# A change to a kernel

A Trainium2 kernel in raw Bass. Each change is traced through the code before it is run; then its result is given, and at the end why.

## The inputs

From the reference program:

~~~python
kernel_name = 'mk_perceiver_d2_seqx_r4_6875f8'
~~~

The reference program's inputs, by name, type and shape:

~~~text
x: float32 [2, 256, 256]
ctx_1024: float32 [2, 4096, 256]
L0_xattn_Wq: float32 [256, 512]
L0_xattn_Wk: float32 [256, 512]
L0_xattn_Wv: float32 [256, 512]
L0_xattn_Wo: float32 [512, 256]
L0_xattn_bo: float32 [256]
L0_attn_wq: float32 [256, 256]
L0_attn_wk: float32 [256, 256]
L0_attn_wv: float32 [256, 256]
L0_attn_wgq: float32 [256, 128]
L0_attn_wgk: float32 [256, 128]
L0_attn_wgv: float32 [256, 128]
L0_attn_r_out_w: float32 [128, 256]
L0_attn_gate_local_w: float32 [16, 16]
L0_attn_gate_remote_w: float32 [16, 16]
L0_attn_w_out: float32 [256, 256]
L0_ffn_gate_w: float32 [256, 8]
L0_ffn_w1: float32 [8, 256, 1024]
L0_ffn_b1: float32 [8, 1024]
L0_ffn_w2: float32 [8, 1024, 256]
L0_ffn_b2: float32 [8, 256]
L1_xattn_wq: float32 [256, 256]
L1_xattn_bq: float32 [256]
L1_xattn_wk: float32 [256, 256]
L1_xattn_bk: float32 [256]
L1_xattn_wv: float32 [256, 256]
L1_xattn_bv: float32 [256]
L1_xattn_wo: float32 [256, 256]
L1_xattn_bo: float32 [256]
L1_attn_w: float32 [256]
L1_attn_u: float32 [256]
L1_attn_mix_k: float32 [256]
L1_attn_mix_v: float32 [256]
L1_attn_mix_r: float32 [256]
L1_attn_Wk: float32 [256, 256]
L1_attn_Wv: float32 [256, 256]
L1_attn_Wr: float32 [256, 256]
L1_attn_Wo: float32 [256, 256]
L1_ffn_Wr: float32 [8, 256]
L1_ffn_W1: float32 [8, 256, 1024]
L1_ffn_W2: float32 [8, 1024, 256]
~~~

## The kernel

This version passes the check below. Parts that the changes do not touch are left out, as marked.

~~~python
import numpy as np
import concourse.bass as bass
from concourse import mybir
from contextlib import ExitStack
F32 = mybir.dt.float32
F32R = mybir.dt.float32r
U32 = mybir.dt.uint32
ALU = mybir.AluOpType
ACT = mybir.ActivationFunctionType
AX = mybir.AxisListType
B, S, D = 2, 256, 256
TOK = B * S
TT = TOK // 128
# ... lines 14 to 16 left out
KT = CHUNK // 128
# ... lines 18 to 36 left out
def perceiver(nc, ins, out, upto=6):
    ctx = ExitStack()
    with ctx:
# ... lines 40 to 50 left out
        x = sb("x", [128, TT, D])
# ... lines 52 to 62 left out
        c_in = sb("c_in", [128, KT, D])
# ... lines 64 to 72 left out
        bias = sb("bias", [128, 16])
        row = sb("row", [1, 256])
        bank = [ctx.enter_context(nc.psum_tensor(f"bank{i}", [128, 512], F32)) for i in (0, 1)]
# ... lines 76 to 84 left out
        CA = {c.layer: phase(f"ca{c.layer}", "w w0 whl qp q wo wop op res bias" + (" wT wTc pad clear" if c.layer else "")) for c in (X0, X1)}
# ... lines 86 to 90 left out
            def n(self, key, count):
                return count + self.base[key]
        POOL_HEADS, DVE_HEADS = (0, 1, 2, 4, 6, 7), (3, 5)
        def summed(i, h):
            key, mine = ("acc", POOL_HEADS) if h in POOL_HEADS else ("accd", DVE_HEADS)
            return key, (i * len(mine) + mine.index(h) + 1) * KT
        def max_counts(c, b):
            return dict(qh=c.heads, qhh=2 * c.groups, ql=c.heads, ctx=16 * NCH, tr=2 * NCH, ch=2 * NCH, cl=2 * NCH,
                        kp=c.tiles * NCH, kev=c.tiles * NCH, s=c.heads * NCH, red=c.heads * NCH,
                        m=1, mt=1, mr=1, md=16 if c.layer == 0 else 128)
        def att_counts(c, b):
            own = (dict(z=1, acc=len(POOL_HEADS) * KT * NCH, accd=len(DVE_HEADS) * KT * NCH, osb=0) if c.layer == 0
                   else dict(z=1 - b, acc=0, accd=0, osb=2))
            return dict(ctx=16 * NCH, tr=2 * NCH, ch=2 * NCH, cl=2 * NCH, vp=KT * NCH, v=KT * NCH, khi=c.groups * NCH,
# ... lines 105 to 107 left out
        signals = dict(qh="dve", qhh="act", ql="dve", ctx="sp", tr="pe", ch="act", cl="dve", kp="pe", kev="act", s="pe",
                       red="dve", m="dve", mt="pe", mr="act", md="act", z="pool", vp="pe", v="dve", khi="dve", kl="dve", kone="act",
                       p="act", pfree="pe", acc="pool", accd="dve", d="pe", rd="dve", o="dve", osb="act")
        def once(name, looped, rest=""):
            sems = {k: sem(f"{name}_{k}") for k in (*looped, *rest.split())}
            for k, e in looped.items():
                ahead[e].append(sems[k])
            return Phase(sems, {k: int(k in looped) for k in sems})
# ... lines 116 to 118 left out
        def runs(name, counts):
# ... lines 120 to 122 left out
            for c in (X0, X1):
                for b in range(B):
                    credit = {"s": c.hpt} if name == "max" else {"s": c.ups, **(dict(
                        acc=len(POOL_HEADS) * KT, accd=len(DVE_HEADS) * KT) if c.layer == 0 else {})}
# ... lines 127 to 130 left out
        ln_counts = dict(var=1, std=1, xn=TT, tr=1, xT=2)
# ... lines 132 to 172 left out
        la_GV = arena[:, 6976:7248].rearrange("p (b h d) -> p b h d", b=B, h=NHG)
        la_q = arena[:, 7248:9296].rearrange("p (h q) -> p h q", h=NHL)
        la_gq = arena[:, 9296:10320].rearrange("p (h q) -> p h q", h=NHG)
        la_S = arena[:, 10320:14416].rearrange("p (h k) -> p h k", h=NHL)
        la_PT = arena[:, 14416:18512]
        la_mask = arena[:, 18512:18768]
        la_lmask = arena[:, 18768:18896].rearrange("p (u n) -> p u n", u=2)
        la_m = arena[:, 18896:18920]
        la_r = arena[:, 18920:18944]
        la_rs = arena[:, 18944:18960]
        la_cb, la_cT = arena[:, 18992:19248], arena[:, 19248:19504]
        la_rq, la_rqT = arena[:, 19504:19632], arena[:, 19632:19760]
        la_xp = arena[:, 19760:20272].rearrange("p (f b c n) -> p f b c n", f=2, b=B, c=2)
        la_xs = qT[:, 0, 0:256].rearrange("p (f n) -> p f n", f=2)
        la_LS = P[:, 2, 0:512].rearrange("p (h n) -> p h n", h=NHG)
        la_LPT = P[:, 2, 512:1024]
        la_G = P[:, 3, 0:64].rearrange("p (f h) -> p f h", f=2)
        la_gcol = bias[:, 0:4].rearrange("p (f w) -> p f w", f=2)
        la_keys = [1 if t % 2 == 0 else 2 for t in range(TT)]
        la_bufs = [NHL * k * 128 // 1024 for k in la_keys]
        la_quads = [NHL * k // 4 + 1 for k in la_keys]
        def upto_t(counts, t):
            return sum(counts[:t])
# ... lines 196 to 202 stand in the diff
        top8 = arena[:, 48:80].rearrange("p (t e) -> p t e", t=TT)
        idx8 = arena[:, 80:112].bitcast(U32).rearrange("p (t e) -> p t e", t=TT)
        idxf = arena[:, 112:144].rearrange("p (t e) -> p t e", t=TT)
        tw = arena[:, 144:152].rearrange("p (k t) -> p k t", k=2)
        comb = arena[:, 152:184].rearrange("p (t e) -> p t e", t=TT)
        ohtmp = arena[:, 184:248].rearrange("p (k t e) -> p k t e", k=2, t=TT)
        rank_e = arena[:, 248:280].rearrange("p (t e) -> p t e", t=TT)
        rank = arena[:, 280:288].rearrange("p (k t) -> p k t", k=2)
        tot = arena[:, 288:296]
        incl = arena[:, 296:304]
        combT = arena[0:8, 512:1024]
        b2sb = arena[0:8, 1024:1280]
        b1n = arena[0:64, 1280:1408]
        b1T = arena[:, 1408:1472]
        wr_nat = arena[0:8, 1472:1728]
        w1raw = arena[:, 2048:4096].rearrange("p (f n) -> p f n", f=2)
        w2raw = arena[:, 4096:6144].rearrange("p (k n) -> p k n", k=FM)
        h32 = arena[:, 6144:10240].rearrange("p (m t) -> p m t", m=FM)
        w1_hi, w1_lo = (w_split[:, 2 * n:2 * n + 2, :] for n in range(2))
        w2_hi, w2_lo = (q_lm[:, 8 * n:8 * n + 8, :] for n in range(2))
        h_hi = q_hi[:].rearrange("p h q -> p (h q)").rearrange("p (m t) -> p m t", m=FM)
        h_lo = q_hh[:].rearrange("p h q -> p (h q)").rearrange("p (m t) -> p m t", m=FM)
        rw = {k: sem("rw_" + k) for k in "w v we tr trc mx pj ev sr a a2 o out res".split()}
# ... lines 226 to 233 left out
        rw_vec = bias[:, 0:10].rearrange("p (n f) -> p n f", n=5)
        rw_wexp = bias[:, 10:12]
# ... lines 236 to 238 left out
        cw2 = arena[:, 4096:6144].rearrange("p (k n) -> p k n", k=FM)
        PA = arena[:, 6144:10240].rearrange("p (t s) -> p t s", t=TT)
        PW = arena[:, 10240:14336].rearrange("p (t s) -> p t s", t=TT)
        PWT = arena[:, 14336:18432].rearrange("p (e t) -> p e t", e=E)
        Ptmp = arena[:, 18432:20480].rearrange("p (n s) -> p n s", n=2)
        permT = qT[:, :, :].rearrange("p a t -> p (a t)").rearrange("p (f s) -> p f s", f=2)
        hT = c_in[:, :, :].rearrange("p a t -> p (a t)").rearrange("p (m s) -> p m s", m=FM)
        yS = V[:, :, :].rearrange("p a t -> p (a t)").rearrange("p (e d) -> p e d", e=E)
        iota_s = P[:, 2, :]
        before = P[:, 3, 0:128]
        @program.sync
        def _(sp):
            signal_ahead(sp, "sp")
            sp.dma_start(x[:], ins["x"].rearrange("b (u p) d -> p (b u) d", p=128)).then_inc(x_in, 16)
            def cross(c, stage):
                a = CA[c.layer]
                if c.layer == 0:
                    for n, w in enumerate(("Wq", "Wk", "Wv")):
                        sp.dma_start(w_raw[:, n], ins[f"L0_xattn_{w}"].rearrange("(f p) n -> p f n", p=128)).then_inc(a["w"], 16)
                    sp.dma_start(row[0:1, 0:D], ins["L0_xattn_bo"].rearrange("(a n) -> a n", a=1)).then_inc(a["bias"], 16)
                else:
                    sp.wait_ge(stage_done, BLOCK_ENGINES * stage)
                    for n, w in enumerate(("wq", "wk", "wv")):
                        sp.dma_start(w_nat[:, n], ins[f"L1_xattn_{w}"].rearrange("(o p) n -> p o n", p=128)).then_inc(a["w"], 16)
                    sp.dma_start(wo_nat, ins["L1_xattn_wo"].rearrange("(o p) n -> p o n", p=128)).then_inc(a["w"], 16)
                    sp.dma_start(row[0:1, 0:D], ins["L1_xattn_bo"].rearrange("(a n) -> a n", a=1)).then_inc(a["bias"], 16)
                    for n, w in enumerate(("bq", "bk")):
                        for f in range(2):
                            sp.dma_start(bias[:, 2 * n + f:2 * n + f + 1],
                                         ins[f"L1_xattn_{w}"][128 * f:128 * f + 128].rearrange("(p a) -> p a", a=1)).then_inc(a["bias"], 16)
                    sp.wait_ge(a["pad"], 1)
                    for g in range(4):
                        for j in range(4):
                            h = 4 * g + j
                            sp.dma_start(bias[32 * j:32 * j + 16, 4 + g:5 + g],
                                         ins["L1_xattn_bv"][16 * h:16 * h + 16].rearrange("(p a) -> p a", a=1)).then_inc(a["bias"], 16)
                for b in range(B):
                    chunks = ins["ctx_1024"][b].rearrange("(c k p) d -> c p k d", k=KT, p=128)
                    m, t = MAXP[c.layer, b], ATT[c.layer, b]
                    for ph in (m, t):
# ... lines 279 to 284 left out
                        with sp.Fori(0, NCH) as i:
                            sp.wait_ge(ph["tr"], ph.n("tr", 2 * i))
                            sp.dma_start(c_in[:], chunks[bass.ds(i, 1), :, :, :].rearrange("a p k d -> p (a k) d")).then_inc(ph["ctx"], 16)
                    if b == 1 and c.layer == 0:
                        sp.wait_ge(MAXP[0, 1]["ql"], MAXP[0, 1].n("ql", c.heads))
                        sp.dma_start(wout, ins["L0_xattn_Wo"].rearrange("(k p) n -> p k n", p=128)).then_inc(a["wo"], 16)
            def stage_free(n):
                sp.wait_ge(stage_done, BLOCK_ENGINES * n)
            def local_attention():
                stage_free(1)
                for n, w in enumerate(("wq", "wk", "wv")):
                    sp.dma_start(la_wqkv[:, n], ins[f"L0_attn_{w}"].rearrange("(f p) n -> p f n", p=128)).then_inc(la["w"], 16)
                for n, w in enumerate(("wgq", "wgk", "wgv")):
                    sp.dma_start(la_wg[:, n], ins[f"L0_attn_{w}"].rearrange("(f p) n -> p f n", p=128)).then_inc(la["w"], 16)
                sp.dma_start(la_rout, ins["L0_attn_r_out_w"]).then_inc(la["w"], 16)
                sp.dma_start(la_wout, ins["L0_attn_w_out"].rearrange("(f p) n -> p f n", p=128)).then_inc(la["w"], 16)
                for n, w in enumerate(("gate_local_w", "gate_remote_w")):
                    for f in range(2):
                        sp.dma_start(la_gcol[:, f, n:n + 1],
                                     ins[f"L0_attn_{w}"][8 * f:8 * f + 8, :].rearrange("h (d a) -> (h d) a", a=1)).then_inc(la["w"], 16)
            def dense_mixture():
                stage_free(2)
                sp.dma_start(gate_w, ins["L0_ffn_gate_w"].rearrange("(f p) e -> p f e", p=128)).then_inc(gm["w"], 16)
                sp.dma_start(b2sb, ins["L0_ffn_b2"]).then_inc(gm["w"], 16)
                sp.dma_start(b1n, ins["L0_ffn_b1"].rearrange("e (m p) -> (e m) p", p=128)).then_inc(gm["w"], 16)
                w1d = ins["L0_ffn_w1"].rearrange("e (f p) n -> e p f n", p=128)
                w2d = ins["L0_ffn_w2"].rearrange("e (k p) n -> e p k n", p=128)
                with sp.Fori(0, E) as e:
# ... lines 313 to 319 stand in the diff
                    sp.dma_start(rw_nat[:, n], ins[f"L1_attn_{w}"].rearrange("(o p) n -> p o n", p=128)).then_inc(rw["w"], 16)
                for n, w in enumerate(("w", "u", "mix_k", "mix_v", "mix_r")):
                    for f in range(2):
                        sp.dma_start(rw_vec[:, n, f:f + 1], ins[f"L1_attn_{w}"][128 * f:128 * f + 128].rearrange("(p a) -> p a", a=1)).then_inc(rw["v"], 16)
            def chunk_mixture():
                stage_free(5)
                sp.dma_start(wr_nat, ins["L1_ffn_Wr"]).then_inc(cm["wr"], 16)
                w1d = ins["L1_ffn_W1"].rearrange("e (f p) n -> e p f n", p=128)
                w2d = ins["L1_ffn_W2"].rearrange("e (k p) n -> e p k n", p=128)
                with sp.Fori(0, E) as e:
                    sp.wait_ge(cm["h"], cm.n("h", FM * e))
                    sp.dma_start(cw1, w1d[bass.ds(e, 1)].rearrange("a p f n -> p (a f) n")).then_inc(cm["w"], 16)
                    sp.wait_ge(cm["y"], cm.n("y", e))
                    sp.dma_start(cw2, w2d[bass.ds(e, 1)].rearrange("a p k n -> p (a k) n")).then_inc(cm["w2"], 16)
            cross(X0, 0)
            if upto >= 2: local_attention()
            if upto >= 3: dense_mixture()
            if upto >= 4: cross(X1, 3)
            if upto >= 5: rwkv()
            if upto >= 6: chunk_mixture()
            sp.wait_ge(stage_done, BLOCK_ENGINES * upto)
            sp.dma_start(out.rearrange("b (u p) d -> p (b u) d", p=128), x[:]).then_inc(out_stored, 16)
            sp.wait_ge(out_stored, 16)
        @program.gpsimd
        def _(pool):
# ... lines 345 to 372 left out
            def cross(c, stage):
                for b in range(B):
                    t = ATT[c.layer, b]
                    if c.layer == 0:
                        if b == 1:
                            pool.wait_ge(ATT[0, 0]["d"], ATT[0, 0].n("d", 1))
                        pool.sem_inc(t["acc"], len(POOL_HEADS) * KT)
# ... lines 380 to 393 left out
                    with pool.Fori(0, NCH) as i:
                        for u in POOL_HEADS:
                            pool.wait_ge(t["p"], t.n("p", i * 8 + u + 1))
                            for k in range(KT):
                                pool.wait_ge(t["acc"], t.n("acc", summed(i, u)[1] - KT + k))
                                pool.tensor_tensor(acc_p[:, u, :], acc_p[:, u, :],
                                                   P[:, u % 4, k * S:(k + 1) * S], ALU.add).then_inc(t["acc"], 1)
# ... lines 401 to 437 left out
        def _(act):
# ... lines 439 to 443 left out
            def layer_norm(n):
# ... lines 445 to 448 left out
                act.activation(xnT[:, 0, :], bank[0][:], ACT.Copy).then_inc(ln["xT"], 1)
            def context_high(c, ph, f, i, dst):
                act.wait_ge(ph["tr"], ph.n("tr", 2 * i + f + 1))
                act.activation(c_hi[:, f, :], dst[:], ACT.Copy).then_inc(ph["ch"], 1)
            def cross(c, stage):
                a = CA[c.layer]
                if c.layer == 0:
                    act.wait_ge(a["w"], 48)
                    srcs = [w_raw[:, 1], w_raw[:, 2]]
                    for n, (src, hi) in enumerate(zip(srcs, (wk_hi, wv_hi))):
                        act.activation(hi, src, ACT.Copy).then_inc(a["w0"], 1)
                else:
                    for n in range(3):
                        act.wait_ge(a["wT"], n + 1)
                        pt = bank[n % 2]
                        if n == 0:
                            act.activation(w_raw[:, 0, 0, :], pt[:], ACT.Copy).then_inc(a["wTc"], 1)
                        else:
                            hi = (wk_hi, wv_hi)[n - 1]
                            act.activation(hi[:, :, 0:256], pt[:].rearrange("p (f n) -> p f n", f=2), ACT.Copy).then_inc(a["w0"], 1)
                for b in range(B):
                    m, t = MAXP[c.layer, b], ATT[c.layer, b]
                    for h0 in range(0, c.heads, c.hpg):
# ... lines 472 to 478 left out
                        for dst in (slice(0, 64), slice(64, 128)) if c.layer == 0 else (block(g, 0), block(g, 2)):
                            act.activation(q_hh[dst, h0:h0 + c.hpg, :],
                                           q_hi[r:r + c.rows, h0:h0 + c.hpg, :].bitcast(F32), ACT.Copy).then_inc(m["qhh"], 1)
# ... lines 482 to 487 left out
                    def keep(i, tiles):
                        for n in tiles:
# ... lines 490 to 492 left out
                            dst = Kst[c.layer][:, n, bass.ts(i, CHUNK)]
                            if c.layer == 0:
                                act.activation(dst, src, ACT.Copy)
                                act.activation(k_max[n % 2][:], src, ACT.Copy).then_inc(m["kev"], 1)
                            else:
                                act.activation(dst, src, ACT.Identity, bias=bias[:, 2 + n:3 + n])
                                act.activation(k_max[n % 2][:], src, ACT.Identity, bias=bias[:, 2 + n:3 + n]).then_inc(m["kev"], 1)
# ... lines 500 to 506 left out
                    with act.Fori(0, NCH - 1) as i:
# ... lines 508 to 510 left out
                    act.activation(shift[0:2 * c.heads, :], bank[0][0:2 * c.heads, 0:128], ACT.Copy).then_inc(m["mr"], 1)
# ... lines 512 to 520 left out
                    def keys(i, g):
                        tile, r = hidden_of(c, g)
                        act.activation(k_h1[g % 2][0:64, :], Kst[0][r:r + 64, tile, bass.ts(i, CHUNK)], ACT.Copy).then_inc(t["kone"], 1)
# ... lines 524 to 544 left out
                        keys(0, 1)
                    with act.Fori(0, NCH - 1) as i:
                        chunk(i)
                    chunk(NCH - 1, last=True)
                    if c.layer == 1:
                        act.wait_ge(t["pfree"], t.n("pfree", NCH * c.units + 4))
                        for k in range(2):
                            act.activation(P[:, 0, 512 * k:512 * k + 512], bank[k][:], ACT.Copy).then_inc(t["osb"], 1)
            def local_attention():
                act.wait_ge(la["gt"], 2)
                act.activation(la_gate, bank[2][:, 0:128].rearrange("p (t h) -> p t h", t=TT), ACT.Sigmoid).then_inc(la["g"], 1)
                for t in range(TT):
                    keys, quads = 128 * la_keys[t], upto_t(la_quads, t)
                    act.wait_ge(la["m"], 2 * t + 2)
                    for h in range(NHL):
                        last = act.activation(la_S[:, h, 0:keys], la_S[:, h, 0:keys], ACT.Exp, bias=la_m[:, h:h + 1])
                    for h in range(NHG):
                        last = act.activation(la_LS[:, h, :], la_LS[:, h, :], ACT.Exp, bias=la_m[:, NHL + h:NHL + h + 1])
                    last.then_inc(la["e"], 1)
                    for n in range(1, la_quads[t], 2):
                        act.wait_ge(la["tr"], quads + n + 1)
                        dst = la_LPT if n == la_quads[t] - 1 else la_PT[:, 512 * n:512 * n + 512]
                        act.activation(dst, bank[2 + n % 2][:], ACT.Copy).then_inc(la["pta"], 1)
# ... lines 568 to 583 stand in the diff
                act.wait_ge(rw["pj"], 6)
                for m in range(2):
                    act.activation(rw_sr[:, m].rearrange("p b t -> p (b t)"), bank[2 + m][:], ACT.Sigmoid).then_inc(rw["sr"], 1)
                act.wait_ge(rw["a"], 1)
                act.activation(rw_A[:], rw_A[:], ACT.Exp)
                act.activation(rw_Bc[:], rw_Bc[:], ACT.Exp)
                act.activation(rw_A2[:], rw_A2[:], ACT.Exp)
                act.activation(rw_B2[:], rw_B2[:], ACT.Exp).then_inc(rw["a2"], 1)
            def chunk_mixture():
                act.wait_ge(cm["t"], cm.n("t", 1))
                act.activation(tw[:, 1, :], tw[:, 0, :], ACT.Exp).then_inc(cm["ex"], 1)
                with act.Fori(0, E) as e:
# ... lines 596 to 602 stand in the diff
            cross(X0, 0)
            stage_end(act, 1)
            if upto >= 2:
                layer_norm(1)
                local_attention()
                stage_end(act, 2)
            if upto >= 3:
                layer_norm(2)
                dense_mixture()
                stage_end(act, 3)
            if upto >= 4:
                layer_norm(3)
                cross(X1, 3)
                stage_end(act, 4)
            if upto >= 5:
                layer_norm(4)
                rwkv()
                stage_end(act, 5)
            if upto >= 6:
                layer_norm(5)
                chunk_mixture()
                stage_end(act, 6)
        @program.tensor
        def _(pe):
            mm = nc.tensor.matmul
# ... lines 628 to 640 left out
            def three(dst, pairs):
                for n, (l, r) in enumerate(pairs):
                    last = mm(dst, l, r, start=(n == 0), stop=(n == len(pairs) - 1))
                return last
            def cross(c, stage):
# ... lines 646 to 661 left out
                for n in range(c.tiles):
                    if n >= 2:
                        pe.wait_ge(a["q"], n - 1)
                    for f in range(2):
                        last = mm(bank[2 + n % 2][:], wq[:, f, 128 * n:128 * n + 128], xnT[:, f, :], start=(f == 0), stop=(f == 1))
# ... lines 667 to 674 left out
                for b in range(B):
# ... lines 676 to 689 left out
                    def project(i, n):
# ... lines 691 to 696 left out
                        cols = slice(128 * n, 128 * n + 128)
                        pairs = [(w[:, f, cols], v[:, f, :]) for f in range(2)
                                 for w, v in ((wk_hi, c_hi), (wk_hi, c_lo), (wk_lo, c_hi))]
                        three(bank[2 + n % 2][:], pairs).then_inc(m["kp"], 1)
                    def maxima(i, n, heads):
                        pe.wait_ge(m["kev"], m.n("kev", c.tiles * i + n + 1))
                        for j in heads:
# ... lines 704 to 708 left out
                            for qt in range(2):
                                last = mm(score[h % 2][:, 512 * qt:512 * qt + 512], q_hi[:, h, 128 * qt:128 * qt + 128],
# ... lines 711 to 725 left out
                    with pe.Fori(0, NCH - 1) as i:
# ... lines 727 to 737 left out
                    for k in range(2):
                        for n in range(4):
                            mm(bank[k][:, 128 * n:128 * n + 128], zeros[:], zeros[:], start=(n == 0), stop=False, skip_group_check=True)
# ... lines 741 to 745 left out
                    def weigh(i, u):
                        if c.layer == 0:
# ... lines 748 to 750 left out
                            for k in range(KT):
                                for j in range(2):
                                    p = u // 2
                                    last = mm(bank[p // 2][64 * j:64 * j + 64, S * (p % 2):S * (p % 2) + S],
# ... lines 755 to 757 left out
                        else:
# ... lines 759 to 761 left out
                            for j in range(4):
                                last = mm(bank[g // 2][32 * j:32 * j + 32, S * (g % 2):S * (g % 2) + S],
# ... lines 764 to 766 left out
                    def chunk(i, first=False, last=False):
                        def values(k):
# ... lines 769 to 771 left out
                            cols = slice(128 * k, 128 * k + 128)
                            pairs = [(v[:, f, cols], w[:, f, 0:c.hid]) for f in range(2)
                                     for v, w in ((c_hi, wv_hi), (c_hi, wv_lo), (c_lo, wv_hi))]
                            three(bank[3][:, 0:c.hid], pairs).then_inc(t["vp"], 1)
                        def scores(u):
# ... lines 777 to 787 left out
                            if c.layer == 0:
                                hl, h1 = k_hl[g % 2], k_h1[g % 2]
                                for k in range(KT):
                                    o = score[u % 2][:, S * k:S * k + S]
                                    cols = slice(128 * k, 128 * k + 128)
                                    mm(o, hl[:, cols], q_hh[:, g, :], start=True, stop=False)
                                    last = mm(o, h1[0:65, cols], q_lm[0:65, g, :], start=False, stop=True)
                            else:
                                cols = slice(128 * (u % KT), 128 * (u % KT) + 128)
                                for j in range(0, 4, 2):
                                    h = 4 * g + j
                                    o = score[u % 2][:, S * j:S * j + 2 * S]
                                    last = mm(o, k_st[h // 2 % 4][:, cols], q_hh[:, h:h + 2, :], start=True, stop=True)
# ... lines 801 to 820 left out
                    with pe.Fori(1, NCH - 1) as i:
# ... lines 822 to 826 left out
                    if c.layer == 0:
# ... lines 828 to 830 left out
                        for h in range(8):
                            p, j = h // 2, h % 2
                            last = mm(score[0][64 * j:64 * j + 64, S * p:S * p + S], ones[:, 0:64], acc_p[:, h, :],
                                      start=True, stop=True, tile_position=(0, 64 * j))
                        last.then_inc(t["d"], 1)
                    else:
                        pe.wait_ge(t["osb"], t.n("osb", 2))
                        for k in range(2):
                            last = mm(score[0][:, 512 * k:512 * k + 512], den_pick[:], P[:, 0, 512 * k:512 * k + 512], start=True, stop=True)
# ... lines 840 to 842 left out
                pe.wait_ge(a["bias"], 16 if c.layer == 0 else 16 * 21)
                pe.wait_ge(ATT[c.layer, 1]["o"], ATT[c.layer, 1].n("o", 4))
                for n in range(TT):
                    if n >= 2:
                        pe.wait_ge(a["res"], n - 1)
                    for k in range(4):
                        mm(bank[2 + n % 2][:, 0:D], oT[:, k, 128 * n:128 * n + 128], wout[:, k, :], start=(k == 0), stop=False)
                    mm(bank[2 + n % 2][:, 0:D], ones[0:1, :], row[0:1, 0:D], start=False, stop=True).then_inc(a["op"], 1)
            def local_attention():
                pe.wait_ge(la["w"], 192)
                step = [0]
                def project(pairs, out=None):
# ... lines 855 to 859 left out
                    for k, (l, r) in enumerate(pairs):
                        last = mm(bank[2 + n % 2][:, 0:width], l, r, start=(k == 0), stop=(k == len(pairs) - 1))
# ... lines 862 to 877 left out
                for t in range(TT):
                    for f in range(2):
                        last = mm(bank[2][:, 32 * t:32 * t + 32], la_QT[:, f, 128 * t:128 * t + 128], la_G[:, f, :],
# ... lines 881 to 884 left out
                for t in range(TT):
# ... lines 886 to 888 left out
                    for n in range(la_bufs[t]):
                        if bufs >= 2:
                            pe.wait_ge(la["sb"], bufs - 1)
                        for h in range(hpb):
                            hh = n * hpb + h
                            last = mm(score[bufs % 2][:, keys * h:keys * h + keys], la_q[:, hh, :],
                                      la_KT[:, hh // 8, b * S:b * S + keys], start=True, stop=True)
# ... lines 896 to 899 left out
                    for h in range(NHG):
                        last = mm(bank[1][:, LAT * h:LAT * h + LAT], la_gq[:, h, :], la_GKT[:, b * LAT:b * LAT + LAT], start=True, stop=True)
# ... lines 902 to 918 left out
                    for h in range(NHL):
                        for k in range(nk):
                            blk = h * nk + k
                            mm(bank[0][:, 17 * h:17 * h + 17], la_PT[:, 128 * blk:128 * blk + 128], la_V[:, 2 * b + k, h, :],
                               start=(k == 0), stop=(k == nk - 1))
                    for h in range(0, NHG, 2):
                        last = mm(bank[0][:, 272 + 17 * h:306 + 17 * h], la_LPT[:, 64 * h:64 * h + 128],
# ... lines 926 to 930 left out
                    mm(bank[1][:, 256:512], la_rqT, la_rout, start=True, stop=True).then_inc(la["rem"], 1)
# ... lines 932 to 936 left out
                    for f in range(2):
                        last = mm(bank[1][:, 256:512], la_cT[:, 128 * f:128 * f + 128], la_wout[:, f, :], start=(f == 0), stop=(f == 1))
                    last.then_inc(la["out"], 1)
            def logits(g, n, w):
                pe.wait_ge(LN[n]["xT"], LN[n].n("xT", 2))
                for t in range(TT):
                    for f in range(2):
                        last = mm(bank[2][:, E * t:E * t + E], xnT[:, f, 128 * t:128 * t + 128], w[:, f, :], start=(f == 0), stop=(f == 1))
                last.then_inc(g["lp"], 1)
            def dense_mixture():
                pe.wait_ge(gm["w"], 48)
                logits(gm, 2, gate_w)
                nc.tensor.transpose(bank[3][:, 0:64], b1n, ident[0:64, 0:64]).then_inc(gm["bt"], 1)
                pe.wait_ge(gm["cT"], 1)
                for t in range(TT):
                    last = nc.tensor.transpose(bank[2][0:8, 128 * t:128 * t + 128], comb[:, t, :], ident[:])
                last.then_inc(gm["cTc"], 1)
                pe.wait_ge(gm["b2"], 1)
                for t in range(TT):
                    last = mm(score[0][:, D * t:D * t + D], combT[:, 128 * t:128 * t + 128], b2sb, start=True, stop=True)
                last.then_inc(gm["done"], 1)
                pe.wait_ge(gm["done"], 2)
                with pe.Fori(0, E) as e:
                    pe.wait_ge(em["w1l"], em.n("w1l", e + 1))
                    for m in range(FM):
                        if m < 2:
                            pe.wait_ge(em["g"], em.n("g", FM * e))
                        else:
                            pe.wait_ge(em["g"], em.n("g", FM * e + m - 1))
# ... lines 966 to 972 stand in the diff
                            pe.wait_ge(em["acc"], em.n("acc", TT * e))
# ... lines 974 to 981 stand in the diff
                for n in range(4):
                    if n >= 2:
                        pe.wait_ge(rw["trc"], n - 1)
                    for f in range(2):
                        for o in range(2):
                            last = nc.tensor.transpose(bank[n % 2][:, 256 * f + 128 * o:256 * f + 128 * o + 128],
                                                       rw_nat[:, n, o, 128 * f:128 * f + 128], ident[:])
                    last.then_inc(rw["tr"], 1)
                pe.wait_ge(rw["trc"], 4)
                for n, (w, src) in enumerate(((0, rw_xk), (1, rw_xv), (2, rw_xr))):
                    pe.wait_ge(rw["mx"], n + 1)
                    for m in range(2):
                        dst = (score[0][:, 512 * m:512 * m + 512], score[1][:, 512 * m:512 * m + 512], bank[2 + m][:])[n]
                        for f in range(2):
                            last = mm(dst, rw_W[:, w, f, 128 * m:128 * m + 128], src[:, f].rearrange("p b t -> p (b t)"),
                                      start=(f == 0), stop=(f == 1))
                        last.then_inc(rw["pj"], 1)
                pe.wait_ge(rw["o"], 1)
                for t in range(TT):
                    if t >= 2:
                        pe.wait_ge(rw["res"], t - 1)
                    b, u = t // 2, t % 2
                    for f in range(2):
                        last = mm(bank[t % 2][:, 0:D], rw_out[:, f, b, 128 * u:128 * u + 128], rw_W[:, 3, f, :], start=(f == 0), stop=(f == 1))
                    last.then_inc(rw["out"], 1)
            def chunk_mixture():
# ... lines 1008 to 1016 left out
                for t in range(TT):
                    for k in range(t + 1):
                        mm(bank[3][:, 8 * t:8 * t + 8], ones[:] if k < t else before, comb[:, k, :], start=(k == 0), stop=(k == t))
                for k in range(TT):
                    last = mm(bank[3][:, 32:40], ones[:], comb[:, k, :], start=(k == 0), stop=(k == TT - 1))
                last.then_inc(cm["c"], 1)
                pe.wait_ge(cm["pw"], cm.n("pw", TT))
                for n in range(4):
                    f, half = n // 2, n % 2
                    for t in range(TT):
                        last = mm(score[n // 2][:, 512 * half:512 * half + 512], xn[:, t, 128 * f:128 * f + 128],
                                  PA[:, t, 512 * half:512 * half + 512], start=(t == 0), stop=(t == TT - 1))
                    last.then_inc(cm["pm"], 1)
                for e in range(E):
# ... lines 1031 to 1034 left out
                pe.wait_ge(cm["trc"], cm.n("trc", 1 + E))
                pe.wait_ge(cm["pmc"], cm.n("pmc", 4))
                with pe.Fori(0, E) as e:
                    pe.wait_ge(cm["w"], cm.n("w", 16 * e + 16))
                    for m in range(FM):
                        if m < 2:
                            pe.wait_ge(cm["g"], cm.n("g", FM * e))
                        else:
                            pe.wait_ge(cm["g"], cm.n("g", FM * e + m - 1))
                        for f in range(2):
                            last = mm(bank[m % 2][:, 0:128], cw1[:, f, 128 * m:128 * m + 128], permT[:, f, bass.ts(e, 128)],
                                      start=(f == 0), stop=(f == 1))
                        last.then_inc(cm["h"], 1)
                    pe.wait_ge(cm["g"], cm.n("g", FM * e + FM))
                    pe.wait_ge(cm["w2"], cm.n("w2", 16 * e + 16))
                    pe.wait_ge(cm["yc"], cm.n("yc", e))
                    for k in range(FM):
                        last = mm(bank[2][:, 0:D], hT[:, k, :], cw2[:, k, :], start=(k == 0), stop=(k == FM - 1))
                    last.then_inc(cm["y"], 1)
                pe.wait_ge(cm["yc"], cm.n("yc", E))
                for t in range(TT):
                    if t >= 2:
                        pe.wait_ge(cm["res"], cm.n("res", t - 1))
                    for e in range(E):
                        last = mm(bank[t % 2][:, 0:D], PWT[:, e, 128 * t:128 * t + 128], yS[:, e, :], start=(e == 0), stop=(e == E - 1))
# ... lines 1060 to 1086 left out
        def _(dve):
# ... lines 1088 to 1093 left out
            def layer_norm(n):
# ... lines 1095 to 1104 left out
                for t in range(TT):
                    v.tensor_scalar(xn[:, t, :], x[:, t, :], mv[:, t, 0:1], rstd[:, t:t + 1], ALU.subtract, ALU.mult).then_inc(ln["xn"], 1)
# ... lines 1107 to 1109 left out
            def context_low(ph, f, i, src):
                dve.wait_ge(ph["ch"], ph.n("ch", 2 * i + f + 1))
                v.tensor_tensor(c_lo[:, f, :], src[:], c_hi[:, f, :].bitcast(F32), ALU.subtract).then_inc(ph["cl"], 1)
            def cross(c, stage):
                a = CA[c.layer]
                if c.layer == 0:
                    for n, (hi, lo) in enumerate(((wk_hi, wk_lo), (wv_hi, wv_lo))):
                        dve.wait_ge(a["w0"], n + 1)
                        v.tensor_tensor(lo, w_raw[:, n + 1], hi.bitcast(F32), ALU.subtract).then_inc(a["whl"], 1)
                else:
                    link(v.memset(bias[:, 4:8], 0.0))
# ... lines 1121 to 1127 left out
                    for n, (hi, lo) in enumerate(((wk_hi, wk_lo), (wv_hi, wv_lo))):
                        dve.wait_ge(a["w0"], n + 1)
                        v.tensor_tensor(lo[:, :, 0:256], bank[(n + 1) % 2][:].rearrange("p (f n) -> p f n", f=2),
                                        hi[:, :, 0:256].bitcast(F32), ALU.subtract).then_inc(a["whl"], 1)
                    dve.wait_ge(a["bias"], 16 * 21)
                for n in range(c.tiles):
# ... lines 1134 to 1136 left out
                    else:
                        v.tensor_scalar(qT[:, 2 + n, :], bank[2 + n % 2][:], bias[:, n:n + 1], c.scale, ALU.add, ALU.mult).then_inc(a["q"], 1)
# ... lines 1139 to 1144 left out
                for b in range(B):
# ... lines 1146 to 1153 left out
                    for h in range(c.heads):
# ... lines 1155 to 1157 left out
                        v.scalar_tensor_tensor(out=q_lm[0:64, h, :] if c.layer == 0 else q_hh[block(g, 1), h, :],
                                               in0=qT[rows, qt0 + h // c.hpt, toks],
                                               scalar=mask[rows, h % c.hpt:h % c.hpt + 1], in1=q_hi[rows, h, :].bitcast(F32),
                                               op0=ALU.mult, op1=ALU.subtract).then_inc(m["ql"], 1)
                    def reduce(i, heads):
                        for h in heads:
                            dve.wait_ge(m["s"], m.n("s", i * c.heads + h + 1))
                            v.tensor_reduce(mx[:, bass.ds(i, 1), 2 * h:2 * h + 2], score[h % 2][:].rearrange("p (q k) -> p q k", q=2),
# ... lines 1166 to 1171 left out
                    with dve.Fori(0, NCH - 1) as i:
# ... lines 1173 to 1181 left out
                    def split(i, g):
                        n = i * c.groups + g
                        tile, r = hidden_of(c, g)
                        src = Kst[c.layer][r:r + c.rows, tile, bass.ts(i, CHUNK)]
# ... lines 1186 to 1194 left out
                        v.tensor_tensor(rest, src, high.bitcast(F32), ALU.subtract).then_inc(t["kl"], 1)
# ... lines 1196 to 1237 left out
                    with dve.Fori(0, NCH - 1) as i:
# ... lines 1239 to 1248 left out
                    else:
                        v.reciprocal(P[:, 1, :], score[0][:]).then_inc(t["rd"], 1)
                        dve.wait_ge(t["rd"], t.n("rd", 1))
                        for k in range(4):
                            link(v.tensor_tensor(oT[:, k, toks], bank[k // 2][:, S * (k % 2):S * (k % 2) + S], P[:, 1, S * k:S * k + S],
                                                 ALU.mult))
                            v.tensor_scalar(oT[:, k, toks], oT[:, k, toks], bias[:, 4 + k:5 + k], None, ALU.add).then_inc(t["o"], 1)
                for n in range(TT):
                    dve.wait_ge(a["op"], n + 1)
                    v.tensor_tensor(x[:, n, :], bank[2 + n % 2][:, 0:D], x[:, n, :], ALU.add).then_inc(a["res"], 1)
            def local_attention():
# ... lines 1260 to 1274 left out
                for n, (dst, width) in enumerate(dsts):
# ... lines 1276 to 1332 left out
            def top_two(g):
                dve.wait_ge(g["lp"], 1)
                link(v.tensor_copy(lg, bank[2][:, 0:E * TT].rearrange("p (t e) -> p t e", t=TT)))
# ... lines 1336 to 1340 left out
                link(last)
                link(v.tensor_copy(idxf, idx8))
                v.tensor_tensor(tw[:, 0, :], top8[:, :, 1], top8[:, :, 0], ALU.subtract).then_inc(g["t"], 1)
                dve.wait_ge(g["ex"], 1)
                link(v.tensor_scalar(tw[:, 0, :], tw[:, 1, :], 1.0, None, ALU.add))
                link(v.reciprocal(tw[:, 0, :], tw[:, 0, :]))
                link(v.tensor_tensor(tw[:, 1, :], tw[:, 0, :], tw[:, 1, :], ALU.mult))
            def dense_mixture():
                dve.wait_ge(gm["bt"], 1)
                v.tensor_copy(b1T, bank[3][:, 0:64]).then_inc(gm["btc"], 1)
                for f in range(2):
                    last = v.tensor_copy(c_hi[:, f, :], xnT[:, f, :])
                link(last)
                last = v.tensor_tensor(c_lo[:], xnT, c_hi[:].bitcast(F32), ALU.subtract)
                link(last)
                top_two(gm)
                for t in range(TT):
                    for k in range(2):
                        last = v.tensor_scalar(ohtmp[:, k, t, :], iota8[:], idxf[:, t, k:k + 1], tw[:, k, t:t + 1], ALU.is_equal, ALU.mult)
                link(last)
                v.tensor_tensor(comb, ohtmp[:, 0], ohtmp[:, 1], ALU.add).then_inc(gm["cT"], 1)
                dve.wait_ge(gm["cTc"], 1)
                v.tensor_copy(combT, bank[2][0:8, :]).then_inc(gm["b2"], 1)
# ... lines 1364 to 1385 stand in the diff
                    dve.wait_ge(rw["tr"], n + 1)
                    v.tensor_copy(rw_W[:, n], bank[n % 2][:].rearrange("p (f n) -> p f n", f=2)).then_inc(rw["trc"], 1)
                xt = xnT.rearrange("p f (b t) -> p f b t", b=B)
                v.memset(rw_xp[:, :, :, 0:1], 0.0)
                for f in range(2):
                    last = v.tensor_copy(rw_xp[:, f, :, 1:S], xt[:, f, :, 0:S - 1])
                link(last)
                link(v.tensor_tensor(full(rw_d), xnT.rearrange("p f t -> p (f t)"), full(rw_xp), ALU.subtract))
                dve.wait_ge(rw["v"], 160)
                for n, dst in enumerate((rw_xk, rw_xv, rw_xr)):
                    for f in range(2):
                        last = v.scalar_tensor_tensor(out=dst[:, f], in0=rw_d[:, f], scalar=rw_vec[:, 2 + n, f:f + 1],
                                                      in1=rw_xp[:, f], op0=ALU.mult, op1=ALU.add)
                    last.then_inc(rw["mx"], 1)
                dve.wait_ge(rw["we"], 1)
                link(v.tensor_scalar(rw_wexp, rw_wexp, -1.0, None, ALU.mult))
                v.memset(rw_o[:, :, :, 0:1], NEG)
                v.memset(rw_p[:, :, :, 0:1], 0.0)
                link(v.memset(rw_q[:, :, :, 0:1], 0.0))
                dve.wait_ge(rw["pj"], 4)
                v.tensor_copy(full(rw_k), score[0][:])
                link(v.tensor_copy(full(rw_v), score[1][:]))
                for m in range(2):
# ... lines 1409 to 1418 left out
                for m in range(2):
                    v.tensor_tensor(rw_A[:, m], rw_o[:, m, :, 0:S], rw_no[:, m], ALU.subtract)
                    v.tensor_tensor(rw_Bc[:, m], rw_Bc[:, m], rw_no[:, m], ALU.subtract)
                    v.scalar_tensor_tensor(out=rw_A2[:, m], in0=rw_o[:, m, :, 0:S], scalar=rw_wexp[:, m:m + 1],
                                           in1=rw_o[:, m, :, 1:S + 1], op0=ALU.add, op1=ALU.subtract)
                    last = v.tensor_tensor(rw_B2[:, m], rw_k[:, m], rw_o[:, m, :, 1:S + 1], ALU.subtract)
# ... lines 1425 to 1443 left out
                for t in range(TT):
                    dve.wait_ge(rw["out"], t + 1)
                    v.tensor_tensor(x[:, t, :], bank[t % 2][:, 0:D], x[:, t, :], ALU.add).then_inc(rw["res"], 1)
            def chunk_mixture():
# ... lines 1448 to 1458 left out
                link(v.tensor_tensor(incl, incl, tot, ALU.subtract))
# ... lines 1460 to 1477 left out
                for e in range(E):
                    dve.wait_ge(cm["tr"], cm.n("tr", e + 2))
                    v.tensor_copy(PWT[:, e, :], bank[2 + e % 2][:]).then_inc(cm["trc"], 1)
                with dve.Fori(0, E) as e:
                    dve.wait_ge(cm["y"], cm.n("y", e + 1))
                    v.tensor_copy(yS[:, bass.ds(e, 1), :].rearrange("p a d -> p (a d)"), bank[2][:, 0:D]).then_inc(cm["yc"], 1)
                for t in range(TT):
                    dve.wait_ge(cm["s"], cm.n("s", t + 1))
                    v.tensor_tensor(x[:, t, :], bank[t % 2][:, 0:D], x[:, t, :], ALU.add).then_inc(cm["res"], 1)
# ... lines 1487 to 1518 left out
def kernel(**inputs):
# ... lines 1520 to 1527 left out
    out = nc.dram_tensor("out_x", (B, S, D), F32, kind="ExternalOutput").ap()
# ... lines 1529 to 1531 left out
~~~

## The check

Each version is built for the chip and then run in the instruction-level simulator with its race detector on. The run must end, and the outputs must be finite and agree with the reference within bounds. A version can fail by a data race, a semaphore race, a deadlock, NaN or inf, wrong values, a read of memory that it has not written, or a refusal by the build. The simulator fills memory that was never written with NaN and refuses most reads of bytes that still belong to an earlier tile.

## Change 1, to the kernel above

~~~diff
--- before.py
+++ after.py
@@ -196,7 +196,7 @@
         E, F = 8, 1024
         FM = F // 128
         gm = {k: sem("gm_" + k) for k in "w lp t ex cT cTc b2 done bt btc".split()}
-        em = once("em", dict(w="sp", w1h="act", w1l="dve", w2h="act", w2l="dve", h="pe", g="act", hh="dve", hl="dve", y="pe", acc="dve"))
+        em = once("em", dict(w="sp", w2="sp", w1h="act", w1l="dve", w2h="act", w2l="dve", h="pe", g="act", hh="dve", hl="dve", y="pe", acc="dve"))
         cm = once("cm", dict(w="sp", w2="sp", h="pe", g="act", y="pe", yc="dve"), "lp t ex c pw pm pmc tr trc s res iota wr")
         gate_w = arena[:, 0:16].rearrange("p (f e) -> p f e", f=2)
         lg = arena[:, 16:48].rearrange("p (t e) -> p t e", t=TT)
@@ -313,7 +313,7 @@
                     sp.wait_ge(em["w1l"], em.n("w1l", e))
                     sp.dma_start(w1raw, w1d[bass.ds(e, 1)].rearrange("a p f n -> p (a f) n")).then_inc(em["w"], 16)
                     sp.wait_ge(em["w2l"], em.n("w2l", e))
-                    sp.dma_start(w2raw, w2d[bass.ds(e, 1)].rearrange("a p k n -> p (a k) n")).then_inc(em["w"], 16)
+                    sp.dma_start(w2raw, w2d[bass.ds(e, 1)].rearrange("a p k n -> p (a k) n")).then_inc(em["w2"], 16)
             def rwkv():
                 stage_free(4)
                 for n, w in enumerate(("Wk", "Wv", "Wr", "Wo")):
@@ -568,16 +568,25 @@
             def dense_mixture():
                 act.wait_ge(gm["t"], 1)
                 act.activation(tw[:, 1, :], tw[:, 0, :], ACT.Exp).then_inc(gm["ex"], 1)
-                with act.Fori(0, E) as e:
-                    act.wait_ge(em["w"], em.n("w", 32 * e + 32))
+                def high_w1(e):
+                    act.wait_ge(em["w"], em.n("w", 16 * e + 16))
                     act.wait_ge(em["h"], em.n("h", FM * e))
                     act.activation(w1_hi, w1raw, ACT.Copy).then_inc(em["w1h"], 1)
-                    act.wait_ge(em["y"], em.n("y", TT * e))
-                    act.activation(w2_hi, w2raw, ACT.Copy).then_inc(em["w2h"], 1)
+                def expert(e, last=False):
                     for m in range(FM):
                         act.wait_ge(em["h"], em.n("h", FM * e + m + 1))
                         act.wait_ge(em["hl"], em.n("hl", FM * e))
-                        act.activation(h32[:, m, :], bank[m % 2][:], ACT.Gelu, bias=b1T[:, bass.ds(e * FM + m, 1)]).then_inc(em["g"], 1)
+                        act.activation(h32[:, m, :], bank[m % 2][:], ACT.Gelu_apprx_tanh, bias=b1T[:, bass.ds(e * FM + m, 1)]).then_inc(em["g"], 1)
+                        if m == 1:
+                            act.wait_ge(em["w2"], em.n("w2", 16 * e + 16))
+                            act.wait_ge(em["y"], em.n("y", TT * e))
+                            act.activation(w2_hi, w2raw, ACT.Copy).then_inc(em["w2h"], 1)
+                    if not last:
+                        high_w1(e + 1)
+                high_w1(0)
+                with act.Fori(0, E - 1) as e:
+                    expert(e)
+                expert(E - 1, last=True)
             def rwkv():
                 act.wait_ge(rw["v"], 160)
                 act.activation(rw_wexp, rw_vec[:, 0, :], ACT.Exp).then_inc(rw["we"], 1)
@@ -596,7 +605,7 @@
                     for m in range(FM):
                         act.wait_ge(cm["h"], cm.n("h", FM * e + m + 1))
                         act.wait_ge(cm["y"], cm.n("y", e))
-                        act.activation(hT[:, m, :], bank[m % 2][:, 0:128], ACT.Gelu).then_inc(cm["g"], 1)
+                        act.activation(hT[:, m, :], bank[m % 2][:, 0:128], ACT.Gelu_apprx_tanh).then_inc(cm["g"], 1)
             signal_ahead(act, "act")
             act.wait_ge(const_ready, 1)
             layer_norm(0)
@@ -966,7 +975,6 @@
                         cols = slice(128 * m, 128 * m + 128)
                         three(bank[m % 2][:], [(w[:, f, cols], r[:, f, :]) for f in range(2)
                                                for w, r in ((w1_hi, c_hi), (w1_hi, c_lo), (w1_lo, c_hi))]).then_inc(em["h"], 1)
-                    pe.wait_ge(em["hl"], em.n("hl", FM * e + FM))
                     pe.wait_ge(em["w2l"], em.n("w2l", e + 1))
                     for t in range(TT):
                         if t < 2:
@@ -974,8 +982,13 @@
                         else:
                             pe.wait_ge(em["acc"], em.n("acc", TT * e + t - 1))
                         cols = slice(128 * t, 128 * t + 128)
-                        three(bank[2 + t % 2][:, 0:D], [(h[:, k, cols], w[:, k, :]) for k in range(FM)
-                                                        for h, w in ((h_hi, w2_hi), (h_hi, w2_lo), (h_lo, w2_hi))]).then_inc(em["y"], 1)
+                        for k in range(FM):
+                            if t == 0:
+                                pe.wait_ge(em["hl"], em.n("hl", FM * e + k + 1))
+                            for n, (h, w) in enumerate(((h_hi, w2_hi), (h_hi, w2_lo), (h_lo, w2_hi))):
+                                last = mm(bank[2 + t % 2][:, 0:D], h[:, k, cols], w[:, k, :],
+                                          start=(k == 0 and n == 0), stop=(k == FM - 1 and n == 2))
+                        last.then_inc(em["y"], 1)
             def rwkv():
                 pe.wait_ge(rw["w"], 64)
                 pe.wait_ge(LN[4]["xT"], LN[4].n("xT", 2))
@@ -1364,22 +1377,30 @@
                 dve.wait_ge(gm["done"], 1)
                 v.tensor_tensor(x[:], score[0][:].rearrange("p (t d) -> p t d", t=TT), x[:], ALU.add).then_inc(gm["done"], 1)
                 dve.wait_ge(gm["done"], 2)
-                with dve.Fori(0, E) as e:
+                def low_w1(e):
                     dve.wait_ge(em["w1h"], em.n("w1h", e + 1))
                     v.tensor_tensor(w1_lo, w1raw, w1_hi.bitcast(F32), ALU.subtract).then_inc(em["w1l"], 1)
-                    dve.wait_ge(em["w2h"], em.n("w2h", e + 1))
-                    v.tensor_tensor(w2_lo, w2raw, w2_hi.bitcast(F32), ALU.subtract).then_inc(em["w2l"], 1)
+                def expert(e, last=False):
                     dve.wait_ge(em["y"], em.n("y", TT * e))
                     for m in range(FM):
                         dve.wait_ge(em["g"], em.n("g", FM * e + m + 1))
                         v.tensor_copy(h_hi[:, m, :], h32[:, m, :]).then_inc(em["hh"], 1)
                         dve.wait_ge(em["hh"], em.n("hh", FM * e + m + 1))
                         v.tensor_tensor(h_lo[:, m, :], h32[:, m, :], h_hi[:, m, :].bitcast(F32), ALU.subtract).then_inc(em["hl"], 1)
+                        if m == 3:
+                            dve.wait_ge(em["w2h"], em.n("w2h", e + 1))
+                            v.tensor_tensor(w2_lo, w2raw, w2_hi.bitcast(F32), ALU.subtract).then_inc(em["w2l"], 1)
+                    if not last:
+                        low_w1(e + 1)
                     for t in range(TT):
                         dve.wait_ge(em["y"], em.n("y", TT * e + t + 1))
                         dve.wait_ge(em["acc"], em.n("acc", TT * e))
                         v.scalar_tensor_tensor(out=x[:, t, :], in0=bank[2 + t % 2][:, 0:D], scalar=comb[:, t, bass.ds(e, 1)],
                                                in1=x[:, t, :], op0=ALU.mult, op1=ALU.add).then_inc(em["acc"], 1)
+                low_w1(0)
+                with dve.Fori(0, E - 1) as e:
+                    expert(e)
+                expert(E - 1, last=True)
             def rwkv():
                 full = lambda a: a.rearrange("p m b t -> p (m b t)")
                 for n in range(4):
~~~

### Trace

1. Hunks in diff order.
- The `em` dict gains `w2="sp"`: one new semaphore, signalled ahead once by SP, base 1.
- SP: the `w2raw` DMA now adds 16 to `em["w2"]` instead of `em["w"]`.
- ACT `dense_mixture`: the loop is split into `high_w1` and `expert`. `w1_hi` for e+1 moves to the end of expert e, and `w2_hi` moves after m == 1. `Gelu` becomes `Gelu_apprx_tanh`, reading banks 0/1 and writing `h32`.
- ACT `chunk_mixture`: same function change, writing `hT`.
- PE: the wait on all of `hl` is removed, and per-k waits are added at t == 0. `three` is unrolled over k into banks 2/3.
- DVE: `w2_lo` moves after m == 3, and `w1_lo` for e+1 moves before the four `acc` updates. Seven looped trips plus one static call.

2. Is `em["w2"]` set up with the right base? `once` appends each looped semaphore to `ahead[e]` and gives it base 1, exactly for keys in `looped`. `em.n("w2", 16*e+16)` is 17 at e=0, 33 at e=1 and 129 at e=7. SP supplies 1 + 16(e+1), so the values agree. `em["w"]` now receives only `w1raw` increments, and its wait changed from 32e+32 to 16e+16, so e=0 needs 17 and e=7 needs 129. No printed line still uses the 32-step count.

3. Can two DMAs fill one count together? The Trainium skill's DMA page warns that in-flight DMAs sharing one semaphore can pass a wait early. `w1raw` DMA e+1 is issued after `sp.wait_ge(em["w1l"], em.n("w1l", e))` in its own trip, meaning low_w1(e) has completed. That followed `w1h`, which followed ACT's wait for DMA e's full 16. For w2, the chain is DMA e, ACT's `em["w2"]` wait, `w2h`, DVE's `w2l`, then DMA e+1. Each semaphore has at most one DMA in flight, so every wait names one completed transfer.

4. `w1_hi` overwriting. high_w1(e+1) waits for `em["h"]` ≥ FM(e+1)+1 with FM = 8: 9 before expert 1, 33 before expert 4, 57 before expert 7. PE's last h matmul of expert e has then read `w1_hi` and `w1_lo`. DVE's read of the old `w1_hi` in low_w1(e) precedes those matmuls through `pe.wait_ge(em["w1l"], em.n("w1l", e + 1))`. Both readers are covered.

5. `w1_lo` overwriting. Does DVE now write it too early, ahead of the acc loop? low_w1(e+1) waits `w1h` ≥ e+2 plus base. ACT raises that only after seeing all eight h of expert e. So PE has finished with `w1_lo`, and the early placement is ordered. The DVE read of `w1raw` is behind the same `w1h`, which followed the DMA.

6. `w2_hi` overwriting. ACT waits `em["y"]` ≥ TT*e+1 (TT = 4): 1 at e=0, 17 at e=4, 29 at e=7. That closes PE's reads for expert e-1. DVE's read of the old `w2_hi` ended with `w2l` ≥ e, which PE waited for before those y matmuls. For `w2_lo`, DVE itself waits `y` ≥ TT*e at the top of `expert`, before m == 3. `w2raw` is refilled only after `w2l`, and DVE reached that through `w2h`, so ACT's read is finished as well.

7. PE's y phase. Is `h_hi` or `h_lo` read before it is written, now that `em.n("hl", FM*e+FM)` is gone? At t=0 the waits are FM*e+k+1: raw 2 for k=0, 9 for k=7 at e=0, and 65 for k=7 at e=7. DVE increments `hl` for slice m after waiting `hh` for the same slice, so count k+1 covers both halves. Tiles t=1..3 come later on the same queue, after all eight waits. The next expert's DVE writes wait for `y` ≥ TT*(e+1). Closed.

8. Accumulation group. The three products for each k start only at `k == 0 and n == 0` and stop at `k == FM - 1 and n == 2`. That is 24 matmuls into one bank, as `three` gave with the same pair order. While t=0 is paused on `hl`, PE issues nothing else, so no other start clears bank 2. The skill's PSUM page makes a start clear the whole bank, but t=1 uses bank 3, and t=2 waits for `acc` ≥ TT*e+1. `last` is the final matmul and carries the y increment once per t.

9. Bank sharing. DVE reads banks 2/3 in the acc loop while PE may start expert e+1 into banks 0/1. ACT reads bank m%2 after h m+1, and PE refills that bank after `g` ≥ FM*e+m-1. For m=2 that is the g of m=0, although ACT has the `w2_hi` copy between m=1 and m=2. Disjoint banks or an ordering wait exist in every case.

10. Deadlock walk, e=0. SP issues w1(0) and w2(0). ACT high_w1(0) gives DVE low_w1(0), then PE h0 and h1. ACT g0 and g1 follow, then `w2_hi`, needing only w2 DMA 0 and y at base. PE h2 needs g0, h3 needs g1, h4 needs g2, which ACT issues after the copy. DVE runs m=0..3, waits `w2h` (available), and raises `w2l`. PE finishes h7, waits `w2l`, and consumes hl 1..8. ACT high_w1(1) needs h = 8 and DMA w1(1), which SP issued after `w1l` ≥ 1. DVE low_w1(1) then completes before acc, which PE t=2 needs. No cycle.

11. Middle and last trips. At e=4 SP is at w1(5), needing `w1l` ≥ 5, raised during DVE expert 3, then w2(5), needing `w2l` ≥ 5, raised in DVE expert 4 at m == 3. ACT at m == 1 of e=4 needs only w2(4), which needed `w2l` ≥ 4. At e=7, `last=True` skips high_w1(8) and low_w1(8), and SP has only eight transfers. Both helpers ran eight times: one ahead plus seven in the loop. PE's eight trips match.

12. Is the static `expert(7)` legal with `bass.ds(e*FM+m, 1)`? It gives columns 56..63 of the 64-column `b1T`, and `bass.ds(7,1)` indexes `comb` inside E=8. `chunk(NCH - 1, last=True)` already uses dynamic slicing helpers with integers. `16*(e+1)+16` is affine, like the product in `summed`.

13. `h32` and `b1T`. ACT writes `h32[:, m]` after `hl` ≥ FM*e, so DVE has read the old slice. `b1T` is written early by DVE, before `w1l`. Gelu still waits on h, which depends on `w1l`, so that chain remains.

14. Values. `Gelu_apprx_tanh` differs slightly from the erf form. The reference body is not printed, so which form it uses cannot be read. The skill's ScalarE page names a separate gelu_apprx_tanh set. Its swap with Exp costs table loads only, and the Exp calls stand outside the expert loops. Operands are the same fp32 PSUM input and SBUF outputs. The difference between the forms is a small absolute error, so a value failure is possible but weak. Whether the simulator implements that function is likewise not shown.

15. Weighing: no ordering fault was found. The riskiest new access is DVE's early write of `w1_lo` for e+1 while PE could still be in expert e. ACT's `act.wait_ge(em["h"], em.n("h", FM * e))` inside `high_w1(e + 1)`, passed on by `w1h`, closes it. The residual risk is the changed activation function. The version should pass.

Verdict before the run: it passes the check (chance of passing: 86 in 100).

### Result

The version passed the check.

## Why change 1 passed

A near version failed with a semaphore race:

~~~text
SemaphoreRace: Activation (I-1661) waits for semaphore $204 em_w >= 17, which can be met by SP (I-168) (incremented it to 17) and also by SP (I-170) (incremented it to 33): on hardware the wait may pass after either.
~~~

From that version to this one:

~~~diff
--- before.py
+++ after.py
@@ -197,5 +197,5 @@
         FM = F // 128
         gm = {k: sem("gm_" + k) for k in "w lp t ex cT cTc b2 done bt btc".split()}
-        em = once("em", dict(w="sp", w1h="act", w1l="dve", w2h="act", w2l="dve", h="pe", g="act", hh="dve", hl="dve", y="pe", acc="dve"))
+        em = once("em", dict(w="sp", w2="sp", w1h="act", w1l="dve", w2h="act", w2l="dve", h="pe", g="act", hh="dve", hl="dve", y="pe", acc="dve"))
         cm = once("cm", dict(w="sp", w2="sp", h="pe", g="act", y="pe", yc="dve"), "lp t ex c pw pm pmc tr trc s res iota wr")
         gate_w = arena[:, 0:16].rearrange("p (f e) -> p f e", f=2)
@@ -314,5 +314,5 @@
                     sp.dma_start(w1raw, w1d[bass.ds(e, 1)].rearrange("a p f n -> p (a f) n")).then_inc(em["w"], 16)
                     sp.wait_ge(em["w2l"], em.n("w2l", e))
-                    sp.dma_start(w2raw, w2d[bass.ds(e, 1)].rearrange("a p k n -> p (a k) n")).then_inc(em["w"], 16)
+                    sp.dma_start(w2raw, w2d[bass.ds(e, 1)].rearrange("a p k n -> p (a k) n")).then_inc(em["w2"], 16)
             def rwkv():
                 stage_free(4)
@@ -570,5 +570,5 @@
                 act.activation(tw[:, 1, :], tw[:, 0, :], ACT.Exp).then_inc(gm["ex"], 1)
                 def high_w1(e):
-                    act.wait_ge(em["w"], em.n("w", 32 * e + 16))
+                    act.wait_ge(em["w"], em.n("w", 16 * e + 16))
                     act.wait_ge(em["h"], em.n("h", FM * e))
                     act.activation(w1_hi, w1raw, ACT.Copy).then_inc(em["w1h"], 1)
@@ -579,5 +579,5 @@
                         act.activation(h32[:, m, :], bank[m % 2][:], ACT.Gelu_apprx_tanh, bias=b1T[:, bass.ds(e * FM + m, 1)]).then_inc(em["g"], 1)
                         if m == 1:
-                            act.wait_ge(em["w"], em.n("w", 32 * e + 32))
+                            act.wait_ge(em["w2"], em.n("w2", 16 * e + 16))
                             act.wait_ge(em["y"], em.n("y", TT * e))
                             act.activation(w2_hi, w2raw, ACT.Copy).then_inc(em["w2h"], 1)
~~~

The split of the ACT waits is where this could most easily break. `high_w1` must know that the `w1raw` transfer has landed, while `w2_hi` must know the same of `w2raw`. In trip 0 SP waits `w1l` and `w2l` only at their base, so both transfers are in flight together.

In the near version both added 16 to `em_w`. Its `act.wait_ge(em["w"], em.n("w", 32 * e + 16))` asked for 17. The message says that I-168 (to 17) or I-170 (to 33) can meet it; these are likely the two SP transfers of trip 0. The deciding rule is behind the message: an increment that a wait did not count but that could stand in for a counted one must be ordered after the wait or after the increments that it counted, and the second transfer's is ordered after neither. The DMA page gives the chip reason: engines finish independently, so two DMAs in flight on one semaphore can fill a count before the first has landed.

Here `w2raw` adds to `em["w2"]`, and each semaphore has one transfer in flight. The next `w1raw` waits `sp.wait_ge(em["w1l"], em.n("w1l", e))`, and `w1l` follows `w1h`, which follows ACT's wait for the full count. The next `w2raw` is held likewise by `w2l`. Before this change the passing kernel shared `em["w"]` safely, because ACT waited only for `32 * e + 32`, the sum of both.

The early `w1_hi` and `w1_lo` writes are held by `act.wait_ge(em["h"], em.n("h", FM * e))`.

The trace in hindsight. The forecast was right. Step 3 decided it: it asked whether two DMAs can fill one count, and closed it for both semaphores. Step 2 had the right counts: 17, 33 and 129 for `w2`.

Step 11 is false in "needs only w2(4)": ACT at m == 1 also waits `em.n("y", TT * e)`, a value of 17 at e=4 with the base. Expert 3's y matmuls supply it, so the step's conclusion stands.

Step 15 ranked the early `w1_lo` write as riskiest; the near run shows the shared DMA count was the nearer danger.

Step 14 left open the reference's Gelu form and the simulator's support for `Gelu_apprx_tanh`. The pass settles that the function ran and stayed within bounds on these inputs, but not which form the reference uses.

To carry over. When a wait for the sum of two DMAs is split so that each buffer is used as it lands, check whether both transfers can be in flight on one semaphore; if so, each needs its own, or the second must be ordered after the first has landed or after the wait for it.
